# A change to a kernel

A Trainium2 kernel in Tile. Each change is traced through the code before it is run; then its result is given, and at the end why.

## The inputs

The reference program's inputs, by name, type and shape:

~~~text
x: float32 [2, 128, 64, 64]
L0_conv_embed_w: float32 [128, 128]
L0_conv_embed_b: float32 [128]
L0_conv_outc_w: float32 [128, 128]
L0_conv_outc_b: float32 [128]
L0_conv_ln_g: float32 [2, 128]
L0_conv_ln_b: float32 [2, 128]
L0_conv_in_w: float32 [2, 512, 128]
L0_conv_conv_w: float32 [2, 256, 1, 4]
L0_conv_conv_b: float32 [2, 256]
L0_conv_xproj_w: float32 [2, 40, 256]
L0_conv_dtproj_w: float32 [2, 256, 8]
L0_conv_dtproj_b: float32 [2, 256]
L0_conv_A_log: float32 [2, 256, 16]
L0_conv_ssm_D: float32 [2, 256]
L0_conv_mout_w: float32 [2, 128, 256]
L0_conv_ffn_w1: float32 [2, 512, 128]
L0_conv_ffn_b1: float32 [2, 512]
L0_conv_ffn_w2: float32 [2, 128, 512]
L0_conv_ffn_b2: float32 [2, 128]
L1_conv_Wq: float32 [128, 128, 3, 3]
L1_conv_bq: float32 [128]
L1_conv_Wk: float32 [128, 128, 3, 3]
L1_conv_bk: float32 [128]
L1_conv_Wv: float32 [128, 128, 3, 3]
L1_conv_bv: float32 [128]
L1_conv_Wo: float32 [128, 128, 1, 1]
L1_conv_bo: float32 [128]
L2_conv_wq: float32 [128, 128]
L2_conv_bq: float32 [128]
L2_conv_wk: float32 [128, 128]
L2_conv_bk: float32 [128]
L2_conv_wv: float32 [128, 128]
L2_conv_bv: float32 [128]
L2_conv_gamma: float32 [1]
L3_conv_conv_w: float32 [4, 128, 128, 3, 3]
L3_conv_conv_b: float32 [4, 128]
L3_conv_attn_in_w: float32 [384, 128]
L3_conv_attn_in_b: float32 [384]
L3_conv_attn_out_w: float32 [128, 128]
L3_conv_attn_out_b: float32 [128]
L3_conv_ln_g: float32 [128]
L3_conv_ln_b: float32 [128]
L3_conv_fus_w: float32 [128, 512]
L3_conv_fus_b: float32 [128]
~~~

## The kernel

This version passes the check below. Parts that the changes do not touch are left out, as marked.

~~~python
from contextlib import ExitStack
import concourse.bass as bass
from concourse import mybir
from concourse._compat import with_exitstack
F32 = mybir.dt.float32
AF = mybir.ActivationFunctionType
ALU = mybir.AluOpType
AX = mybir.AxisListType
PSUM = bass.MemoryType.PSUM
ACT = mybir.EngineType.Activation
B, C, H, W = 2, 128, 64, 64
N = H * W
P = 128
CH = 512
NCH = N // CH
RPC = CH // W
NL = 2
DS = 16
DI = 2 * C
NJ = DI // P
R = (C + 15) // 16
NX = R + 2 * DS
KC = 4
NH = 8
HD = C // NH
SCALES = (1, 2, 4, 8)
NS = len(SCALES)
LN_EPS = 1e-5
EXP_LN_SET = "natural_log_exp_and_others"
K_ID, K_CM, K_HS, K_VS, K_ONE = 0, 128, 256, 512, 528
NK = 656
_VEC = [("embed_b", 1), ("outc_b", 1)]
# ... lines 33 to 41 left out
VEC, NV = {}, 0
# ... lines 43 to 45 left out
WL_IN, WL_XP, WL_MO, WL_W1, WL_W2 = 0, 512, 592, 848, 1360
NWL = 1872
WS_O, WS_Q, WS_K, WS_V, WS_IN, WS_OUT, WS_FUS = 0, 128, 256, 384, 512, 896, 1024
NWS = 1536
@with_exitstack
def tile_conv_seq(ctx: ExitStack, tc, x, consts, vecs, wemb, wlay, wconv, wdt, wqkv, wsmall, wms, out):
    nc = tc.nc
    kp = ctx.enter_context(tc.tile_pool(name="const", bufs=1))
    kc = kp.tile([P, NK], F32, name="kc")
    vec = kp.tile([P, NV], F32, name="vec")
    we = kp.tile([P, 2, C], F32, name="we")
    ws = kp.tile([P, NWS], F32, name="ws")
    xt = kp.tile([P, B, H + 2, W + 2], F32, name="xt")
    nc.sync.dma_start(kc, consts)
    nc.sync.dma_start(vec, vecs)
    nc.sync.dma_start(we, wemb)
    def xv(b, c):
        return xt[:, b, 1 + c * RPC : 1 + (c + 1) * RPC, 1 : W + 1]
    def rows(ap):
        return ap.rearrange("p (h w) -> p h w", w=W)
    for b in range(B):
# ... lines 67 to 73 left out
    cm = kc[:, K_CM : K_CM + P]
    ones = kc[:, K_ONE : K_ONE + P]
    def v1(name, i=0):
        return vec[:, VEC[name] + i : VEC[name] + i + 1]
    def pick(row, k, m=P):
        return ident[:k, row : row + 1].to_broadcast([k, m])
    def layer_norm(n, src, centred, dst, g, beta, sp, mm, mmtag, stat, stattag):
        var = stat.tile([8, CH], F32, name="var", tag=stattag)
        for i in range(n):
            pc = mm.tile([P, CH], F32, name="pc", tag=mmtag)
            nc.tensor.matmul(pc, lhsT=cm, rhs=src(i), start=True, stop=True)
            nc.vector.tensor_copy(centred(i), pc)
            sq = sp.tile([P, CH], F32, name="sq", tag="sq", bufs=2)
            nc.scalar.activation(sq, pc, AF.Square)
            at = K_VS + 8 - i
            nc.tensor.matmul(var[:n], lhsT=kc[:, at : at + n], rhs=sq, start=(i == 0), stop=(i == n - 1))
        ve = sp.tile([8, CH], F32, name="ve", tag="ve", bufs=1)
        nc.vector.tensor_scalar(ve[:n], var[:n], LN_EPS, None, ALU.add)
        rs = sp.tile([8, CH], F32, name="rs", tag="rs", bufs=1)
        nc.scalar.activation(rs[:n], ve[:n], AF.Ln)
        nc.scalar.activation(rs[:n], rs[:n], AF.Exp, scale=-0.5)
        nt = sp.tile([8, CH], F32, name="nt", tag="sq", bufs=2)
        nc.vector.tensor_tensor(nt[:n], rs[:n], rs[:n], ALU.mult)
        nc.vector.tensor_tensor(nt[:n], nt[:n], ve[:n], ALU.mult)
        nc.vector.tensor_scalar(nt[:n], nt[:n], -0.5, 1.5, ALU.mult, ALU.add)
        nc.vector.tensor_tensor(rs[:n], rs[:n], nt[:n], ALU.mult)
        for i in range(n):
            pr = mm.tile([P, CH], F32, name="pr", tag=mmtag)
            nc.tensor.matmul(pr, lhsT=pick(i, n), rhs=rs[:n], start=True, stop=True)
            nc.vector.scalar_tensor_tensor(dst(i), centred(i), g, pr, ALU.mult, ALU.mult)
            nc.vector.tensor_scalar(dst(i), dst(i), beta, None, ALU.add)
    with ExitStack() as s, tc.manual_schedule(engines={ACT}):
        wp = s.enter_context(tc.tile_pool(name="l0w", bufs=1))
        sp = s.enter_context(tc.tile_pool(name="l0s", bufs=1))
        mm = s.enter_context(tc.tile_pool(name="l0mm", bufs=2, space=PSUM))
        bc = s.enter_context(tc.tile_pool(name="l0bc", bufs=2, space=PSUM))
        dap = s.enter_context(tc.tile_pool(name="l0da", bufs=3, space=PSUM))
        yp = s.enter_context(tc.tile_pool(name="l0y", bufs=1, space=PSUM))
        sel = wp.tile([P, 32], F32, name="sel")
        nc.vector.tensor_reduce(sel, ident.rearrange("p (q m) -> p m q", q=4), AX.X, ALU.add)
        fsel = wp.tile([P, 4, 4, 32], F32, name="fsel")
        for g in range(4):
            nc.vector.tensor_copy(fsel[:, g], ident[:, 32 * g : 32 * g + 32].unsqueeze(1).to_broadcast([P, 4, 32]))
        bsel = wp.tile([NX, 2 * DS, 32], F32, name="bsel")
        nc.vector.tensor_copy(bsel, ident[:NX, R:NX].unsqueeze(2).to_broadcast([NX, 2 * DS, 32]))
        def four(g):
            return fsel[:, g].rearrange("p q d -> p (q d)")
        def rep(at):
            return bsel[:, at : at + 4].rearrange("p q d -> p (q d)")
        nc.scalar.preload_act_table_set(EXP_LN_SET)
        wl, wu, wd, am = [], [], [], []
        for l in range(NL):
            w = wp.tile([P, NWL], F32, name=f"wl{l}")
            nc.sync.dma_start(w, wlay[l])
            cw = sp.tile([P, KC, DI], F32, name="cw", tag="h", bufs=6)
            nc.sync.dma_start(cw.rearrange("p k d -> p (k d)"), wconv[l : l + 1, :].to_broadcast([P, KC * DI]))
            d = wp.tile([R, DI], F32, name=f"wd{l}")
            nc.sync.dma_start(d, wdt[l])
            u = wp.tile([P, KC, DI], F32, name=f"wu{l}")
            for k in range(KC):
                nc.vector.tensor_tensor(u[:, k, :], w[:, WL_IN : WL_IN + DI], cw[:, k, :], ALU.mult)
            an = wp.tile([P, NJ * DS], F32, name=f"an{l}")
            nc.scalar.activation(an, vec[:, VEC[f"A_log{l}"] : VEC[f"A_log{l}"] + NJ * DS], AF.Exp)
            nc.vector.tensor_scalar(an, an, -1.0, None, ALU.mult)
            a = wp.tile([P, NJ, 4, 4], F32, name=f"am{l}")
            for g in range(4):
                pa = mm.tile([P, NJ, DS], F32, name="pa", tag="mm")
# ... lines 141 to 147 left out
        for b in range(B):
            def tv(c, b=b):
                return xv(b, c)
            for c in range(NCH):
                pe = mm.tile([P, CH], F32, name="pe", tag="mm")
                nc.tensor.matmul(pe, lhsT=we[:, 0, :], rhs=tv(c), start=True, stop=True)
                nc.scalar.activation(tv(c), rows(pe), AF.Identity, bias=v1("embed_b"))
            for l in range(NL):
                w, u_w, d_w, a_l = wl[l], wu[l], wd[l], am[l]
                g, beta = v1(f"ln_g{l}"), v1(f"ln_b{l}")
                xn = sp.tile([P, KC - 1 + N], F32, name="xn", tag="xn")
                nc.gpsimd.memset(xn[:, : KC - 1], 0.0)
                def xc(c, xn=xn):
                    return xn[:, KC - 1 + c * CH : KC - 1 + (c + 1) * CH]
                layer_norm(NCH, tv, xc, xc, g, beta, sp, bc, "bc", mm, "mm")
                carry = sp.tile([P, NJ, 4, 4], F32, name="carry", tag="carry", bufs=2)
                nc.gpsimd.memset(carry, 0.0)
                us, zs, dts, dtus, bcs = {}, {}, {}, {}, {}
                def project(c):
                    us[c] = sp.tile([P, NJ, CH], F32, name="u", tag="u", bufs=2)
                    zs[c] = sp.tile([P, NJ, CH], F32, name="z", tag="z", bufs=2)
                    for j in range(NJ):
                        pu = mm.tile([P, CH], F32, name="pu", tag="mm")
                        for k in range(KC):
                            nc.tensor.matmul(
                                pu, lhsT=u_w[:, k, j * P : (j + 1) * P], rhs=xn[:, c * CH + k : c * CH + k + CH],
                                start=(k == 0), stop=(k == KC - 1),
                            )
                        nc.scalar.activation(us[c][:, j, :], pu, AF.Silu, bias=v1(f"conv_b{l}", j))
                        pz = mm.tile([P, CH], F32, name="pz", tag="mm")
                        at = WL_IN + DI + j * P
                        nc.tensor.matmul(pz, lhsT=w[:, at : at + P], rhs=xc(c), start=True, stop=True)
                        nc.scalar.activation(zs[c][:, j, :], pz, AF.Silu)
                    nc.scalar.preload_act_table_set(EXP_LN_SET)
                def prepare(c):
                    pd = mm.tile([NX, CH], F32, name="pd", tag="mm")
                    for j in range(NJ):
                        at = WL_XP + j * NX
                        nc.tensor.matmul(pd, lhsT=w[:, at : at + NX], rhs=us[c][:, j, :], start=(j == 0), stop=(j == NJ - 1))
                    dbl = sp.tile([NX, CH], F32, name="dbl", tag="dbl", bufs=2)
                    nc.scalar.copy(dbl, pd)
                    bcs[c] = dbl
                    dt = dts[c] = sp.tile([P, NJ, CH], F32, name="dt", tag="dt", bufs=2)
                    dtu = dtus[c] = sp.tile([P, NJ, CH], F32, name="dtu", tag="dtu", bufs=2)
                    e = sp.tile([P, NJ, CH], F32, name="e", tag="e")
                    w1 = sp.tile([P, NJ, CH], F32, name="w1", tag="w1")
                    for j in range(NJ):
                        pt = mm.tile([P, CH], F32, name="pt", tag="mm")
                        nc.tensor.matmul(pt, lhsT=d_w[:, j * P : (j + 1) * P], rhs=dbl[:R], start=True, stop=True)
                        nc.scalar.activation(e[:, j, :], pt, AF.Abs, bias=v1(f"dt_b{l}", j))
                        nc.vector.tensor_scalar(dt[:, j, :], pt, v1(f"dt_b{l}", j), 0.0, ALU.add, ALU.max)
                    nc.scalar.activation(e, e, AF.Exp, scale=-1.0)
                    nc.vector.tensor_scalar(w1, e, 1.0, None, ALU.add)
                    nc.vector.scalar_tensor_tensor(e, w1, 1.0, e, ALU.subtract, ALU.subtract)
                    nc.vector.tensor_tensor(dt, dt, e, ALU.subtract)
                    nc.scalar.activation(w1, w1, AF.Ln)
                    nc.vector.tensor_tensor(dt, dt, w1, ALU.add)
                    nc.vector.tensor_tensor(dtu, dt, us[c], ALU.mult)
                def spread_bc(c):
                    dbl = bcs.pop(c)
                    for i, name in enumerate(("bb", "cb")):
                        o = sp.tile([P, 4, CH], F32, name=name, tag=name)
                        for m in range(4):
                            pb = mm.tile([P, CH], F32, name="pb", tag="mm")
                            nc.tensor.matmul(pb, lhsT=rep(i * DS + 4 * m), rhs=dbl, start=True, stop=True)
                            nc.scalar.copy(o[:, m, :], pb)
                        bcs[c, i] = o
                def scan(c, between):
                    dt, dtu, bb, cb = dts.pop(c), dtus.pop(c), bcs.pop((c, 0)), bcs.pop((c, 1))
                    u, z = us.pop(c), zs.pop(c)
                    for j in range(NJ):
                        py = yp.tile([P, CH], F32, name="py", tag="y")
                        hs = []
                        for g in range(4):
                            pdt = bc.tile([P, CH], F32, name="pdt", tag="bc")
                            nc.tensor.matmul(pdt, lhsT=four(g), rhs=dt[:, j, :], start=True, stop=True)
                            pdu = bc.tile([P, CH], F32, name="pdu", tag="bc")
                            nc.tensor.matmul(pdu, lhsT=four(g), rhs=dtu[:, j, :], start=True, stop=True)
                            h = sp.tile([P, 4, CH], F32, name="h", tag="h", bufs=6)
                            hs.append(h)
                            nc.vector.tensor_tensor(h, bb, pdu.unsqueeze(1).to_broadcast([P, 4, CH]), ALU.mult)
                            for m in range(4):
                                da = dap.tile([P, CH], F32, name="da", tag="da")
                                nc.scalar.activation(da, pdt, AF.Exp, scale=a_l[:, j, g, m : m + 1])
                                nc.vector.tensor_tensor_scan(h[:, m, :], da, h[:, m, :], carry[:, j, g, m : m + 1], ALU.mult, ALU.add)
                            nc.gpsimd.tensor_copy(carry[:, j, g, :].unsqueeze(2), h[:, :, CH - 1 : CH])
                            nc.gpsimd.tensor_tensor(h, h, cb, ALU.mult)
                            between(4 * j + g)
                        for m in range(4):
                            for g in range(4):
                                nc.tensor.matmul(
                                    py[32 * g : 32 * g + 32, :], lhsT=sel, rhs=hs[g][:, m, :], start=(m == 0), stop=(m == 3),
                                    tile_position=(0, 32 * g),
                                )
                        nc.vector.scalar_tensor_tensor(u[:, j, :], u[:, j, :], v1(f"ssm_D{l}", j), py, ALU.mult, ALU.add)
                    nc.gpsimd.tensor_tensor(z, z, u, ALU.mult)
                    po = mm.tile([P, CH], F32, name="po", tag="mm")
                    for j in range(NJ):
                        at = WL_MO + j * P
                        nc.tensor.matmul(po, lhsT=w[:, at : at + P], rhs=z[:, j, :], start=(j == 0), stop=(j == NJ - 1))
                    nc.vector.tensor_tensor(tv(c), tv(c), rows(po), ALU.add)
                project(0)
                prepare(0)
                spread_bc(0)
                for c in range(NCH):
                    def between(i, c=c):
                        if c + 1 < NCH and i == 2:
                            project(c + 1)
                        if c + 1 < NCH and i == 4:
                            prepare(c + 1)
                    scan(c, between)
                    if c + 1 < NCH:
                        spread_bc(c + 1)
                x2 = sp.tile([P, KC - 1 + N], F32, name="x2", tag="xn")
                def x2v(c, x2=x2):
                    return x2[:, KC - 1 + c * CH : KC - 1 + (c + 1) * CH]
                layer_norm(NCH, tv, x2v, x2v, g, beta, sp, bc, "bc", mm, "mm")
                for c in range(NCH):
                    hid = [sp.tile([P, 2, CH], F32, name=f"hid{i}", tag="uz"[i], bufs=2) for i in range(2)]
                    for f in range(4):
                        ph = dap.tile([P, CH], F32, name="ph", tag="da")
                        at = WL_W1 + f * P
                        nc.tensor.matmul(ph, lhsT=w[:, at : at + P], rhs=x2v(c), start=True, stop=True)
                        nc.scalar.activation(hid[f // 2][:, f % 2, :], ph, AF.Gelu, bias=v1(f"ffn_b1{l}", f))
                    pf = mm.tile([P, CH], F32, name="pf", tag="mm")
                    for f in range(4):
                        at = WL_W2 + f * P
                        nc.tensor.matmul(pf, lhsT=w[:, at : at + P], rhs=hid[f // 2][:, f % 2, :], start=(f == 0), stop=(f == 3))
                    nc.vector.scalar_tensor_tensor(tv(c), rows(pf), v1(f"ffn_b2{l}"), tv(c), ALU.add, ALU.add)
                nc.scalar.preload_act_table_set(EXP_LN_SET)
            for c in range(NCH):
                xr = sp.tile([P, CH], F32, name="xr", tag="e" if c % 2 else "w1")
                nc.sync.dma_start(xr, x[b, :, c * RPC : (c + 1) * RPC, :].rearrange("c h w -> c (h w)"))
                po = mm.tile([P, CH], F32, name="po2", tag="mm")
                nc.tensor.matmul(po, lhsT=we[:, 1, :], rhs=tv(c), start=True, stop=True)
                nc.vector.scalar_tensor_tensor(tv(c), rows(po), v1("outc_b"), rows(xr), ALU.add, ALU.add)
    wbig = ctx.enter_context(tc.tile_pool(name="wbig", bufs=1))
    wq = wbig.tile([P, 3, 9, C], F32, name="wq", tag="wbig")
    nc.sync.dma_start(wq, wqkv)
    nc.sync.dma_start(ws, wsmall)
    QG = 256
    with ExitStack() as s:
        sp = s.enter_context(tc.tile_pool(name="ats", bufs=1))
        pss = s.enter_context(tc.tile_pool(name="atps", bufs=2, space=PSUM))
        pst = s.enter_context(tc.tile_pool(name="atpt", bufs=2, space=PSUM))
        psa = s.enter_context(tc.tile_pool(name="atpa", bufs=1, space=PSUM))
        psm = s.enter_context(tc.tile_pool(name="atpm", bufs=1, space=PSUM))
        def attention(b, project, biases, scale, finish):
            q = sp.tile([P, N], F32, name="q", tag="q")
            k = sp.tile([P, N], F32, name="k", tag="k")
            vt = sp.tile([P, N // P, C], F32, name="vt", tag="vt")
            for which in (1, 2, 0):
                for c2 in range(NCH // 2):
                    pp = pss.tile([P, 2, CH], F32, name="pp", tag="s")
# ... lines 302 to 307 left out
                    vs = sp.tile([P, 2, CH], F32, name="vs", tag="vs", bufs=1)
                    nc.scalar.activation(vs, pp, AF.Identity, bias=biases[which])
                    for i in range(2):
                        pt = pst.tile([P, 4, P], F32, name="pvt", tag="t")
# ... lines 312 to 315 left out
            for grp in range(N // QG):
                pts = [sp.tile([P, 4, QG], F32, name="pt", tag="pt", bufs=10) for _ in range(NCH)]
                rec = sp.tile([P, 2], F32, name="rec", tag="rec", bufs=2)
                for it in range(QG // P):
                    qa = grp * QG + it * P
                    sc = sp.tile([P, N], F32, name="sc", tag="sc", bufs=3)
                    mx = sp.tile([P, NCH // 2], F32, name="mx", tag="mx", bufs=3)
                    for c2 in range(NCH // 2):
                        pq = pss.tile([P, 2, CH], F32, name="pq", tag="s")
# ... lines 325 to 329 left out
                    nm = sp.tile([P, 1], F32, name="nm", tag="nm", bufs=3)
                    nc.vector.tensor_reduce(nm, mx, AX.X, ALU.max)
                    nc.vector.tensor_scalar(nm, nm, -scale, None, ALU.mult)
                    sm = sp.tile([P, 1], F32, name="sm", tag="sm", bufs=3)
                    nc.scalar.activation(sc, sc, AF.Exp, bias=nm, scale=scale, accum_out=sm)
                    nc.vector.reciprocal(rec[:, it : it + 1], sm)
                    for c in range(NCH):
                        pt = pst.tile([P, 4, P], F32, name="ptt", tag="t")
# ... lines 338 to 341 left out
                po = psa.tile([P, QG], F32, name="po", tag="acc")
                for jt in range(N // P):
                    nc.tensor.matmul(po, lhsT=vt[:, jt, :], rhs=pts[jt // 4][:, jt % 4, :], start=(jt == 0), stop=(jt == N // P - 1))
                pr = psm.tile([P, QG], F32, name="pr", tag="m")
                for it in range(QG // P):
                    dg = sp.tile([P, P], F32, name="dg", tag="dg", bufs=2)
                    nc.vector.tensor_scalar(dg, ident, rec[:, it : it + 1], None, ALU.mult)
                    nc.tensor.matmul(pr[:, it * P : (it + 1) * P], lhsT=ones, rhs=dg, start=True, stop=True)
                rb = sp.tile([P, QG], F32, name="rb", tag="rb", bufs=2)
                nc.scalar.copy(rb, pr)
                on = sp.tile([P, QG], F32, name="on", tag="on", bufs=2)
                nc.vector.tensor_tensor(on, po, rb, ALU.mult)
                finish(grp, on)
        def xg(b, grp):
            r = QG // W
            return xt[:, b, 1 + grp * r : 1 + (grp + 1) * r, 1 : W + 1]
        for b in range(B):
            def project(which, c, ps, b=b):
                for tap in range(9):
                    dy, dx = divmod(tap, 3)
                    rhs = xt[:, b, c * RPC + dy : (c + 1) * RPC + dy, dx : dx + W]
                    nc.tensor.matmul(ps, lhsT=wq[:, which, tap, :], rhs=rhs, start=(tap == 0), stop=(tap == 8))
            def finish(grp, on, b=b):
                p2 = psm.tile([P, QG], F32, name="p2", tag="m")
                nc.tensor.matmul(p2, lhsT=ws[:, WS_O : WS_O + C], rhs=on, start=True, stop=True)
                nc.vector.scalar_tensor_tensor(xg(b, grp), rows(p2), v1("bo1"), xg(b, grp), ALU.add, ALU.add)
            attention(b, project, [v1("bq1"), v1("bk1"), v1("bv1")], float(C) ** -0.5, finish)
        wm = wbig.tile([P, NS, 9, C], F32, name="wm", tag="wbig")
        nc.sync.dma_start(wm, wms)
        for b in range(B):
            def project(which, c, ps, b=b):
                at = WS_Q + which * C
                nc.tensor.matmul(ps, lhsT=ws[:, at : at + C], rhs=xv(b, c), start=True, stop=True)
            def finish(grp, on, b=b):
                nc.vector.scalar_tensor_tensor(xg(b, grp), rows(on), v1("gamma"), xg(b, grp), ALU.mult, ALU.add)
            attention(b, project, [v1("bq2"), v1("bk2"), v1("bv2")], 1.0, finish)
    with ExitStack() as s:
        sp = s.enter_context(tc.tile_pool(name="mss", bufs=1))
        mm = s.enter_context(tc.tile_pool(name="msmm", bufs=3, space=PSUM))
        st = s.enter_context(tc.tile_pool(name="msst", bufs=1, space=PSUM))
        pbp = s.enter_context(tc.tile_pool(name="mspb", bufs=2, space=PSUM))
        pac = s.enter_context(tc.tile_pool(name="mspa", bufs=2, space=PSUM))
        spread = sp.tile([P, NS, NS, P], F32, name="spread")
# ... lines 385 to 389 left out
        for b in range(B):
            up, dif = {}, {}
            prev, off, cnt = xt[:, b], 1, 1
            for si in range(1, NS):
                sc_ = SCALES[si]
                hh = H // sc_
                t1 = sp.tile([P, 2 * hh, hh], F32, name=f"t1_{si}", tag="prod", bufs=2)
                sm = sp.tile([P, hh, hh], F32, name=f"sm_{si}", tag=f"sum{si}")
# ... lines 398 to 400 left out
                xs = sp.tile([P, hh + 2, hh + 2], F32, name=f"xs_{si}", tag=f"xs{si}")
# ... lines 402 to 404 left out
                fl = sp.tile([P, hh, hh], F32, name=f"fl_{si}", tag="res")
                rn = min(hh, CH // hh)
                for r0 in range(0, hh, rn):
                    pc = mm.tile([P, CH], F32, name="pcs", tag="mm")
# ... lines 409 to 418 left out
                df = sp.tile([P, hh - 1, hh], F32, name=f"df_{si}", tag="prod", bufs=2)
                nc.vector.tensor_tensor(df, fl[:, 1:, :], fl[:, : hh - 1, :], ALU.subtract)
                ru = up[si] = sp.tile([P, H, hh], F32, name=f"ru_{si}", tag=f"ru{si}")
# ... lines 422 to 428 left out
                dc = dif[si] = sp.tile([P, H, hh - 1], F32, name=f"dc_{si}", tag=f"dc{si}")
                nc.vector.tensor_tensor(dc, ru[:, :, 1:], ru[:, :, : hh - 1], ALU.subtract)
            def features(c):
                f = sp.tile([P, NS, CH], F32, name="f", tag="f", bufs=2)
                pf = mm.tile([P, CH], F32, name="pf0", tag="mm")
# ... lines 434 to 451 left out
                for m in range(3):
                    o = sp.tile([P, NS, CH], F32, name=f"qkv{m}", tag=f"qkv{m}", bufs=2 if m == 2 else 1)
                    for si in range(NS):
                        pq = mm.tile([P, CH], F32, name="pqkv", tag="mm")
# ... lines 456 to 460 left out
            def mix(c, f, qkv):
                q, k, v = qkv
                psc = pac.tile([P, CH], F32, name="psc", tag="acc")
                for si in range(NS):
                    pr = sp.tile([P, NS, CH], F32, name="prod", tag="prod", bufs=2)
# ... lines 466 to 472 left out
                ssb = sp.tile([P, CH], F32, name="ssb", tag="sq", bufs=2)
                nc.scalar.copy(ssb, psc)
                pt = mm.tile([P, CH], F32, name="pst", tag="mm")
# ... lines 476 to 479 left out
                mx = sp.tile([P, g4], F32, name="mx4", tag="mx4")
                nc.vector.tensor_reduce(mx, ptv, AX.X, ALU.max)
                ex = sp.tile([P, g4, NS], F32, name="ex", tag="ex")
                nc.vector.tensor_tensor(ex, ptv, mx.unsqueeze(2).to_broadcast([P, g4, NS]), ALU.subtract)
                nc.scalar.activation(ex, ex, AF.Exp, scale=float(HD) ** -0.5)
                sm = sp.tile([P, g4], F32, name="sm4", tag="sm4")
# ... lines 486 to 489 left out
                pb = mm.tile([P, CH], F32, name="ptb", tag="mm")
                for a in range(4):
                    nc.tensor.transpose(pb[:, a * P : (a + 1) * P], exf[:, a * P : (a + 1) * P], ident)
                at_ = sp.tile([P, CH], F32, name="at", tag="at")
                nc.scalar.copy(at_, pb)
                res = sp.tile([P, NS, CH], F32, name="res", tag="res", bufs=1)
                for si in range(NS):
                    po = pac.tile([P, CH], F32, name="po3", tag="acc")
                    for ti in range(NS):
                        pw = pbp.tile([P, CH], F32, name="pw", tag="pb")
                        nc.tensor.matmul(pw, lhsT=spread[:, si, ti, :], rhs=at_, start=True, stop=True)
                        ov = sp.tile([P, CH], F32, name="ov", tag="ov", bufs=3)
# ... lines 502 to 504 left out
                def rv(i):
                    return res[:, i, :]
                layer_norm(NS, rv, rv, rv, v1("ln_g3"), v1("ln_b3"), sp, mm, "mm", st, "stat")
                pf = pac.tile([P, CH], F32, name="pfus", tag="acc")
# ... lines 509 to 511 left out
                ot = sp.tile([P, CH], F32, name="ot", tag="ot", bufs=2)
# ... lines 513 to 522 left out
    def cols(a):
        a = a.reshape(-1, P, *a.shape[1:])
        return np.moveaxis(a, 1, 0).reshape(P, -1)
# ... lines 526 to 528 left out
        for name, key in (
            ("ln_g", "ln_g"), ("ln_b", "ln_b"), ("conv_b", "conv_b"), ("dt_b", "dtproj_b"), ("ssm_D", "ssm_D"),
            ("ffn_b1", "ffn_b1"), ("ffn_b2", "ffn_b2"), ("A_log", "A_log"),
        ):
# ... lines 533 to 569 left out
_ORDER = ["x", "consts", "vecs", "wemb", "wlay", "wconv", "wdt", "wqkv", "wsmall", "wms"]
def kernel(**inputs):
# ... lines 572 to 578 left out
    for name in _ORDER:
        a = np.ascontiguousarray(laid[name])
        arrays[f"in_{name}"] = a
        args.append(nc.dram_tensor(f"in_{name}", a.shape, mybir.dt.from_np(a.dtype), kind="ExternalInput").ap())
    args.append(nc.dram_tensor("out_0", (B, C, H, W), F32, kind="ExternalOutput").ap())
# ... lines 584 to 588 left out
~~~

## The check

Each version is built for the chip and then run in the instruction-level simulator with its race detector on. The run must end, and the outputs must be finite and agree with the reference within bounds. A version can fail by a data race, a semaphore race, a deadlock, NaN or inf, wrong values, a read of memory that it has not written, or a refusal by the build. The simulator fills memory that was never written with NaN and refuses most reads of bytes that still belong to an earlier tile. Tile gives a tile its slot at its first write; tiles of one tag take their slots in the order in which the code first writes them, while other ready work may be reordered; a deadlock over slots is found when the kernel is built.

## Change 1, to the kernel above

~~~diff
--- before.py
+++ after.py
@@ -26,6 +26,7 @@
 SCALES = (1, 2, 4, 8)
 NS = len(SCALES)
 LN_EPS = 1e-5
+BCB = 2
 EXP_LN_SET = "natural_log_exp_and_others"
 K_ID, K_CM, K_HS, K_VS, K_ONE = 0, 128, 256, 512, 528
 NK = 656
@@ -102,12 +103,12 @@
             nc.tensor.matmul(pr, lhsT=pick(i, n), rhs=rs[:n], start=True, stop=True)
             nc.vector.scalar_tensor_tensor(dst(i), centred(i), g, pr, ALU.mult, ALU.mult)
             nc.vector.tensor_scalar(dst(i), dst(i), beta, None, ALU.add)
-    with ExitStack() as s, tc.manual_schedule(engines={ACT}):
+    with ExitStack() as s, tc.manual_schedule():
         wp = s.enter_context(tc.tile_pool(name="l0w", bufs=1))
         sp = s.enter_context(tc.tile_pool(name="l0s", bufs=1))
         mm = s.enter_context(tc.tile_pool(name="l0mm", bufs=2, space=PSUM))
-        bc = s.enter_context(tc.tile_pool(name="l0bc", bufs=2, space=PSUM))
-        dap = s.enter_context(tc.tile_pool(name="l0da", bufs=3, space=PSUM))
+        bc = s.enter_context(tc.tile_pool(name="l0bc", bufs=3, space=PSUM))
+        dap = s.enter_context(tc.tile_pool(name="l0da", bufs=2, space=PSUM))
         yp = s.enter_context(tc.tile_pool(name="l0y", bufs=1, space=PSUM))
         sel = wp.tile([P, 32], F32, name="sel")
         nc.vector.tensor_reduce(sel, ident.rearrange("p (q m) -> p m q", q=4), AX.X, ALU.add)
@@ -145,142 +146,299 @@
             wl.append(w), wu.append(u), wd.append(d), am.append(a)
         for c in range(NCH):
             nc.sync.dma_start(xv(1, c), x[1, :, c * RPC : (c + 1) * RPC, :])
-        for b in range(B):
-            def tv(c, b=b):
-                return xv(b, c)
-            for c in range(NCH):
-                pe = mm.tile([P, CH], F32, name="pe", tag="mm")
-                nc.tensor.matmul(pe, lhsT=we[:, 0, :], rhs=tv(c), start=True, stop=True)
-                nc.scalar.activation(tv(c), rows(pe), AF.Identity, bias=v1("embed_b"))
-            for l in range(NL):
-                w, u_w, d_w, a_l = wl[l], wu[l], wd[l], am[l]
-                g, beta = v1(f"ln_g{l}"), v1(f"ln_b{l}")
-                xn = sp.tile([P, KC - 1 + N], F32, name="xn", tag="xn")
-                nc.gpsimd.memset(xn[:, : KC - 1], 0.0)
-                def xc(c, xn=xn):
-                    return xn[:, KC - 1 + c * CH : KC - 1 + (c + 1) * CH]
-                layer_norm(NCH, tv, xc, xc, g, beta, sp, bc, "bc", mm, "mm")
-                carry = sp.tile([P, NJ, 4, 4], F32, name="carry", tag="carry", bufs=2)
-                nc.gpsimd.memset(carry, 0.0)
-                us, zs, dts, dtus, bcs = {}, {}, {}, {}, {}
-                def project(c):
-                    us[c] = sp.tile([P, NJ, CH], F32, name="u", tag="u", bufs=2)
-                    zs[c] = sp.tile([P, NJ, CH], F32, name="z", tag="z", bufs=2)
-                    for j in range(NJ):
-                        pu = mm.tile([P, CH], F32, name="pu", tag="mm")
-                        for k in range(KC):
-                            nc.tensor.matmul(
-                                pu, lhsT=u_w[:, k, j * P : (j + 1) * P], rhs=xn[:, c * CH + k : c * CH + k + CH],
-                                start=(k == 0), stop=(k == KC - 1),
-                            )
-                        nc.scalar.activation(us[c][:, j, :], pu, AF.Silu, bias=v1(f"conv_b{l}", j))
-                        pz = mm.tile([P, CH], F32, name="pz", tag="mm")
-                        at = WL_IN + DI + j * P
-                        nc.tensor.matmul(pz, lhsT=w[:, at : at + P], rhs=xc(c), start=True, stop=True)
-                        nc.scalar.activation(zs[c][:, j, :], pz, AF.Silu)
-                    nc.scalar.preload_act_table_set(EXP_LN_SET)
-                def prepare(c):
-                    pd = mm.tile([NX, CH], F32, name="pd", tag="mm")
-                    for j in range(NJ):
-                        at = WL_XP + j * NX
-                        nc.tensor.matmul(pd, lhsT=w[:, at : at + NX], rhs=us[c][:, j, :], start=(j == 0), stop=(j == NJ - 1))
-                    dbl = sp.tile([NX, CH], F32, name="dbl", tag="dbl", bufs=2)
-                    nc.scalar.copy(dbl, pd)
-                    bcs[c] = dbl
-                    dt = dts[c] = sp.tile([P, NJ, CH], F32, name="dt", tag="dt", bufs=2)
-                    dtu = dtus[c] = sp.tile([P, NJ, CH], F32, name="dtu", tag="dtu", bufs=2)
-                    e = sp.tile([P, NJ, CH], F32, name="e", tag="e")
-                    w1 = sp.tile([P, NJ, CH], F32, name="w1", tag="w1")
-                    for j in range(NJ):
-                        pt = mm.tile([P, CH], F32, name="pt", tag="mm")
-                        nc.tensor.matmul(pt, lhsT=d_w[:, j * P : (j + 1) * P], rhs=dbl[:R], start=True, stop=True)
-                        nc.scalar.activation(e[:, j, :], pt, AF.Abs, bias=v1(f"dt_b{l}", j))
-                        nc.vector.tensor_scalar(dt[:, j, :], pt, v1(f"dt_b{l}", j), 0.0, ALU.add, ALU.max)
-                    nc.scalar.activation(e, e, AF.Exp, scale=-1.0)
-                    nc.vector.tensor_scalar(w1, e, 1.0, None, ALU.add)
-                    nc.vector.scalar_tensor_tensor(e, w1, 1.0, e, ALU.subtract, ALU.subtract)
-                    nc.vector.tensor_tensor(dt, dt, e, ALU.subtract)
-                    nc.scalar.activation(w1, w1, AF.Ln)
-                    nc.vector.tensor_tensor(dt, dt, w1, ALU.add)
-                    nc.vector.tensor_tensor(dtu, dt, us[c], ALU.mult)
-                def spread_bc(c):
-                    dbl = bcs.pop(c)
-                    for i, name in enumerate(("bb", "cb")):
-                        o = sp.tile([P, 4, CH], F32, name=name, tag=name)
-                        for m in range(4):
-                            pb = mm.tile([P, CH], F32, name="pb", tag="mm")
-                            nc.tensor.matmul(pb, lhsT=rep(i * DS + 4 * m), rhs=dbl, start=True, stop=True)
-                            nc.scalar.copy(o[:, m, :], pb)
-                        bcs[c, i] = o
-                def scan(c, between):
-                    dt, dtu, bb, cb = dts.pop(c), dtus.pop(c), bcs.pop((c, 0)), bcs.pop((c, 1))
-                    u, z = us.pop(c), zs.pop(c)
-                    for j in range(NJ):
-                        py = yp.tile([P, CH], F32, name="py", tag="y")
-                        hs = []
-                        for g in range(4):
-                            pdt = bc.tile([P, CH], F32, name="pdt", tag="bc")
-                            nc.tensor.matmul(pdt, lhsT=four(g), rhs=dt[:, j, :], start=True, stop=True)
-                            pdu = bc.tile([P, CH], F32, name="pdu", tag="bc")
-                            nc.tensor.matmul(pdu, lhsT=four(g), rhs=dtu[:, j, :], start=True, stop=True)
-                            h = sp.tile([P, 4, CH], F32, name="h", tag="h", bufs=6)
-                            hs.append(h)
-                            nc.vector.tensor_tensor(h, bb, pdu.unsqueeze(1).to_broadcast([P, 4, CH]), ALU.mult)
-                            for m in range(4):
-                                da = dap.tile([P, CH], F32, name="da", tag="da")
-                                nc.scalar.activation(da, pdt, AF.Exp, scale=a_l[:, j, g, m : m + 1])
-                                nc.vector.tensor_tensor_scan(h[:, m, :], da, h[:, m, :], carry[:, j, g, m : m + 1], ALU.mult, ALU.add)
-                            nc.gpsimd.tensor_copy(carry[:, j, g, :].unsqueeze(2), h[:, :, CH - 1 : CH])
-                            nc.gpsimd.tensor_tensor(h, h, cb, ALU.mult)
-                            between(4 * j + g)
-                        for m in range(4):
-                            for g in range(4):
-                                nc.tensor.matmul(
-                                    py[32 * g : 32 * g + 32, :], lhsT=sel, rhs=hs[g][:, m, :], start=(m == 0), stop=(m == 3),
-                                    tile_position=(0, 32 * g),
-                                )
-                        nc.vector.scalar_tensor_tensor(u[:, j, :], u[:, j, :], v1(f"ssm_D{l}", j), py, ALU.mult, ALU.add)
-                    nc.gpsimd.tensor_tensor(z, z, u, ALU.mult)
-                    po = mm.tile([P, CH], F32, name="po", tag="mm")
-                    for j in range(NJ):
-                        at = WL_MO + j * P
-                        nc.tensor.matmul(po, lhsT=w[:, at : at + P], rhs=z[:, j, :], start=(j == 0), stop=(j == NJ - 1))
-                    nc.vector.tensor_tensor(tv(c), tv(c), rows(po), ALU.add)
-                project(0)
-                prepare(0)
-                spread_bc(0)
-                for c in range(NCH):
-                    def between(i, c=c):
-                        if c + 1 < NCH and i == 2:
-                            project(c + 1)
-                        if c + 1 < NCH and i == 4:
-                            prepare(c + 1)
-                    scan(c, between)
-                    if c + 1 < NCH:
-                        spread_bc(c + 1)
-                x2 = sp.tile([P, KC - 1 + N], F32, name="x2", tag="xn")
-                def x2v(c, x2=x2):
-                    return x2[:, KC - 1 + c * CH : KC - 1 + (c + 1) * CH]
-                layer_norm(NCH, tv, x2v, x2v, g, beta, sp, bc, "bc", mm, "mm")
-                for c in range(NCH):
-                    hid = [sp.tile([P, 2, CH], F32, name=f"hid{i}", tag="uz"[i], bufs=2) for i in range(2)]
-                    for f in range(4):
-                        ph = dap.tile([P, CH], F32, name="ph", tag="da")
-                        at = WL_W1 + f * P
-                        nc.tensor.matmul(ph, lhsT=w[:, at : at + P], rhs=x2v(c), start=True, stop=True)
-                        nc.scalar.activation(hid[f // 2][:, f % 2, :], ph, AF.Gelu, bias=v1(f"ffn_b1{l}", f))
-                    pf = mm.tile([P, CH], F32, name="pf", tag="mm")
-                    for f in range(4):
-                        at = WL_W2 + f * P
-                        nc.tensor.matmul(pf, lhsT=w[:, at : at + P], rhs=hid[f // 2][:, f % 2, :], start=(f == 0), stop=(f == 3))
-                    nc.vector.scalar_tensor_tensor(tv(c), rows(pf), v1(f"ffn_b2{l}"), tv(c), ALU.add, ALU.add)
-                nc.scalar.preload_act_table_set(EXP_LN_SET)
-            for c in range(NCH):
-                xr = sp.tile([P, CH], F32, name="xr", tag="e" if c % 2 else "w1")
+        items = [(b, l, c) for b in range(B) for l in range(NL) for c in range(NCH)]
+        NI, NST, NSL = len(items), 8, 32
+        st = [{} for _ in items]
+        carries = {}
+        prev_xn = [None]
+        def has(i):
+            return 0 <= i < NI
+        def vl(name, i, k=0):
+            return v1(f"{name}{items[i][1]}", k)
+        def tv(i):
+            b, _, c = items[i]
+            return xv(b, c)
+        def mmt(name, p=P):
+            return mm.tile([p, CH], F32, name=name, tag="mm")
+        def embed(i):
+            if items[i][1] == 0:
+                st[i]["pe"] = mmt("pe")
+                nc.tensor.matmul(st[i]["pe"], lhsT=we[:, 0, :], rhs=tv(i), start=True, stop=True)
+        def embed_out(i):
+            if items[i][1] == 0:
+                nc.scalar.activation(tv(i), rows(st[i].pop("pe")), AF.Identity, bias=v1("embed_b"))
+        def ln_centre(w, k, i):
+            pc = w["pc", k] = mmt("pc")
+            nc.tensor.matmul(pc, lhsT=cm, rhs=tv(i), start=True, stop=True)
+        def ln_square(w, k, i):
+            if "sq" not in w:
+                w["sq"] = sp.tile([P, 2, CH], F32, name="sq", tag="tmp", bufs=2)
+                w["cen"] = sp.tile([P, 2, CH], F32, name="cen", tag="tmp", bufs=2)
+            pc = w.pop(("pc", k))
+            nc.scalar.activation(w["sq"][:, k, :], pc, AF.Square)
+            nc.scalar.copy(w["cen"][:, k, :], pc)
+        def ln_var(w, n):
+            var = w["var"] = mmt("var", 2)
+            for k in range(n):
+                at = K_VS + 8 - k
+                nc.tensor.matmul(var[:n], lhsT=kc[:, at : at + n], rhs=w["sq"][:, k, :], start=(k == 0), stop=(k == n - 1))
+        def ln_eps(w, n):
+            w["ve"] = sp.tile([2, CH], F32, name="ve", tag="ve")
+            nc.vector.tensor_scalar(w["ve"][:n], w.pop("var")[:n], LN_EPS, None, ALU.add)
+        def ln_rs(w, n):
+            w["rs"] = sp.tile([2, CH], F32, name="rs", tag="rs")
+            nc.scalar.activation(w["rs"][:n], w["ve"][:n], AF.Ln)
+            nc.scalar.activation(w["rs"][:n], w["rs"][:n], AF.Exp, scale=-0.5)
+        def ln_newton(w, n):
+            rs, ve = w["rs"][:n], w["ve"][:n]
+            nt = sp.tile([2, CH], F32, name="nt", tag="nt")
+            nc.gpsimd.tensor_tensor(nt[:n], rs, rs, ALU.mult)
+            nc.gpsimd.tensor_tensor(nt[:n], nt[:n], ve, ALU.mult)
+            nc.gpsimd.tensor_scalar(nt[:n], nt[:n], -0.5, 1.5, ALU.mult, ALU.add)
+            nc.gpsimd.tensor_tensor(rs, rs, nt[:n], ALU.mult)
+        def ln_spread(w, k, n):
+            w["pr", k] = mmt("pr")
+            nc.tensor.matmul(w["pr", k], lhsT=pick(k, n), rhs=w["rs"][:n], start=True, stop=True)
+        def ln_scale(w, k, i):
+            cen = w["cen"][:, k, :]
+            nc.vector.scalar_tensor_tensor(cen, cen, vl("ln_g", i), w.pop(("pr", k)), ALU.mult, ALU.mult)
+        def ln_shift(w, k, i, second):
+            if second:
+                dst = st[i]["x2"] = sp.tile([P, CH], F32, name="x2", tag="x2")
+            else:
+                xn = st[i]["xn"] = sp.tile([P, KC - 1 + CH], F32, name="xn", tag="xn", bufs=2)
+                if items[i][2] == 0:
+                    nc.gpsimd.memset(xn[:, : KC - 1], 0.0)
+                else:
+                    nc.gpsimd.tensor_copy(xn[:, : KC - 1], prev_xn[0][:, CH : CH + KC - 1])
+                prev_xn[0] = xn
+                dst = xn[:, KC - 1 :]
+            nc.scalar.activation(dst, w["cen"][:, k, :], AF.Identity, bias=vl("ln_b", i))
+        def pu_taps(i, j, ks):
+            w = st[i]
+            if ks[0] == 0:
+                if j == 0:
+                    w["u"] = sp.tile([P, NJ, CH], F32, name="u", tag="u", bufs=2)
+                    w["z"] = sp.tile([P, NJ, CH], F32, name="z", tag="z", bufs=2)
+                w["pu"] = mmt("pu")
+            for k in ks:
+                nc.tensor.matmul(
+                    w["pu"], lhsT=wu[items[i][1]][:, k, j * P : (j + 1) * P], rhs=w["xn"][:, k : k + CH],
+                    start=(k == 0), stop=(k == KC - 1),
+                )
+        def pu_out(i, j):
+            nc.scalar.activation(st[i]["u"][:, j, :], st[i].pop("pu"), AF.Identity, bias=vl("conv_b", i, j))
+        def pz_mm(i, j):
+            at = WL_IN + DI + j * P
+            st[i]["pz"] = mmt("pz")
+            nc.tensor.matmul(st[i]["pz"], lhsT=wl[items[i][1]][:, at : at + P], rhs=st[i]["xn"][:, KC - 1 :], start=True, stop=True)
+        def pz_out(i, j):
+            nc.scalar.copy(st[i]["z"][:, j, :], st[i].pop("pz"))
+        def silu(i):
+            for k in "uz":
+                nc.scalar.activation(st[i][k], st[i][k], AF.Silu)
+            nc.scalar.preload_act_table_set(EXP_LN_SET)
+        def xproj(i):
+            w = st[i]
+            pd = w["pd"] = mmt("pd", NX)
+            for j in range(NJ):
+                at = WL_XP + j * NX
+                nc.tensor.matmul(pd, lhsT=wl[items[i][1]][:, at : at + NX], rhs=w["u"][:, j, :], start=(j == 0), stop=(j == NJ - 1))
+        def xproj_out(i):
+            st[i]["dbl"] = sp.tile([NX, CH], F32, name="dbl", tag="dbl")
+            nc.scalar.copy(st[i]["dbl"], st[i].pop("pd"))
+        def dtproj(i, j):
+            st[i]["pt", j] = mmt("pt")
+            nc.tensor.matmul(st[i]["pt", j], lhsT=wd[items[i][1]][:, j * P : (j + 1) * P], rhs=st[i]["dbl"][:R], start=True, stop=True)
+        def dt_abs(i, j):
+            w = st[i]
+            if j == 0:
+                w["e"] = sp.tile([P, NJ, CH], F32, name="e", tag="tmp", bufs=2)
+                w["dt"] = sp.tile([P, NJ, CH], F32, name="dt", tag="dt", bufs=2)
+            pt = w.pop(("pt", j))
+            nc.scalar.activation(w["e"][:, j, :], pt, AF.Abs, bias=vl("dt_b", i, j))
+            nc.vector.tensor_scalar(w["dt"][:, j, :], pt, vl("dt_b", i, j), 0.0, ALU.add, ALU.max)
+        def dt_exp(i):
+            w = st[i]
+            nc.scalar.activation(w["e"], w["e"], AF.Exp, scale=-1.0)
+        def dt_one(i):
+            w = st[i]
+            w["w1"] = sp.tile([P, NJ, CH], F32, name="w1", tag="tmp", bufs=2)
+            nc.scalar.activation(w["w1"], w["e"], AF.Identity, bias=one)
+        def dt_rest(i):
+            w = st[i]
+            nc.vector.scalar_tensor_tensor(w["e"], w["w1"], 1.0, w["e"], ALU.subtract, ALU.subtract)
+            nc.scalar.activation(w["w1"], w["w1"], AF.Ln)
+        def dt_sum(i):
+            w = st[i]
+            nc.vector.tensor_tensor(w["dt"], w["dt"], w["e"], ALU.subtract)
+        def dt_end(i):
+            w = st[i]
+            w["dtu"] = sp.tile([P, NJ, CH], F32, name="dtu", tag="dtu")
+            nc.gpsimd.tensor_tensor(w["dt"], w["dt"], w["w1"], ALU.add)
+            nc.gpsimd.tensor_tensor(w["dtu"], w["dt"], w["u"], ALU.mult)
+        def bc_mm(i, q, m):
+            w = st[i]
+            if m == 0:
+                w["bc", q] = sp.tile([P, 4, CH], F32, name=("bb", "cb")[q], tag=("bb", "cb")[q], bufs=BCB)
+            w["pb"] = mmt("pb")
+            nc.tensor.matmul(w["pb"], lhsT=rep(q * DS + 4 * m), rhs=w["dbl"], start=True, stop=True)
+            nc.scalar.copy(w["bc", q][:, m, :], w.pop("pb"))
+        def spread_dt(g):
+            i, s_ = divmod(g, NST)
+            pdt = st[i]["pdt", s_] = bc.tile([P, CH], F32, name="pdt", tag="bc")
+            nc.tensor.matmul(pdt, lhsT=four(s_ % 4), rhs=st[i]["dt"][:, s_ // 4, :], start=True, stop=True)
+        def spread_dtu(g):
+            i, s_ = divmod(g, NST)
+            pdu = st[i]["pdu", s_] = bc.tile([P, CH], F32, name="pdu", tag="bc")
+            nc.tensor.matmul(pdu, lhsT=four(s_ % 4), rhs=st[i]["dtu"][:, s_ // 4, :], start=True, stop=True)
+        def times_b(g):
+            i, s_ = divmod(g, NST)
+            h = st[i]["h", s_] = sp.tile([P, 4, CH], F32, name="h", tag="h", bufs=6)
+            pdu = st[i].pop(("pdu", s_))
+            nc.vector.tensor_tensor(h, st[i]["bc", 0], pdu.unsqueeze(1).to_broadcast([P, 4, CH]), ALU.mult)
+        def decay(t):
+            g, m = divmod(t, 4)
+            i, s_ = divmod(g, NST)
+            j, gg = divmod(s_, 4)
+            da = st[i]["da", s_, m] = dap.tile([P, CH], F32, name="da", tag="da")
+            nc.scalar.activation(da, st[i]["pdt", s_], AF.Exp, scale=am[items[i][1]][:, j, gg, m : m + 1])
+        def scan(t):
+            g, m = divmod(t, 4)
+            i, s_ = divmod(g, NST)
+            j, gg = divmod(s_, 4)
+            b, l, c = items[i]
+            if (b, l) not in carries:
+                carries[b, l] = sp.tile([P, NJ, 4, 4], F32, name="carry", tag="carry", bufs=2)
+                nc.gpsimd.memset(carries[b, l], 0.0)
+            h, da = st[i]["h", s_], st[i].pop(("da", s_, m))
+            nc.vector.tensor_tensor_scan(h[:, m, :], da, h[:, m, :], carries[b, l][:, j, gg, m : m + 1], ALU.mult, ALU.add)
+            if m == 3:
+                nc.gpsimd.tensor_copy(carries[b, l][:, j, gg, :].unsqueeze(2), h[:, :, CH - 1 : CH])
+                nc.gpsimd.tensor_tensor(h, h, st[i]["bc", 1], ALU.mult)
+        def y_pair(g):
+            i, s_ = divmod(g, NST)
+            j, gg = divmod(s_, 4)
+            if gg == 0:
+                st[i]["py", j] = yp.tile([P, CH], F32, name="py", tag="y")
+            py = st[i]["py", j]
+            for m in range(4):
+                for k in range(2):
+                    r = 32 * (gg + k)
+                    nc.tensor.matmul(
+                        py[r : r + 32, :], lhsT=sel, rhs=st[i]["h", s_ + k][:, m, :], start=(m == 0), stop=(m == 3),
+                        tile_position=(0, r),
+                    )
+        def y_out(i, j):
+            u = st[i]["u"][:, j, :]
+            nc.vector.scalar_tensor_tensor(u, u, vl("ssm_D", i, j), st[i].pop(("py", j)), ALU.mult, ALU.add)
+        def gate(i):
+            nc.gpsimd.tensor_tensor(st[i]["z"], st[i]["z"], st[i]["u"], ALU.mult)
+        def mix_out(i):
+            po = st[i]["po"] = mmt("po")
+            for j in range(NJ):
+                at = WL_MO + j * P
+                nc.tensor.matmul(po, lhsT=wl[items[i][1]][:, at : at + P], rhs=st[i]["z"][:, j, :], start=(j == 0), stop=(j == NJ - 1))
+        def mix_add(i):
+            nc.vector.tensor_tensor(tv(i), tv(i), rows(st[i].pop("po")), ALU.add)
+        def ffn_up(i, f):
+            w = st[i]
+            if f == 0:
+                w["hid"] = sp.tile([P, 4, CH], F32, name="hid", tag="h", bufs=6)
+            ph = mmt("ph")
+            at = WL_W1 + f * P
+            nc.tensor.matmul(ph, lhsT=wl[items[i][1]][:, at : at + P], rhs=w["x2"], start=True, stop=True)
+            nc.scalar.activation(w["hid"][:, f, :], ph, AF.Identity, bias=vl("ffn_b1", i, f))
+        def gelu(i):
+            nc.scalar.activation(st[i]["hid"], st[i]["hid"], AF.Gelu)
+            nc.scalar.preload_act_table_set(EXP_LN_SET)
+        def ffn_down(i, fs):
+            if fs[0] == 0:
+                st[i]["pf"] = mmt("pf")
+            for f in fs:
+                at = WL_W2 + f * P
+                nc.tensor.matmul(st[i]["pf"], lhsT=wl[items[i][1]][:, at : at + P], rhs=st[i]["hid"][:, f, :], start=(f == 0), stop=(f == 3))
+        def ffn_add(i):
+            b, l, c = items[i]
+            if l == NL - 1:
+                xr = st[i]["xr"] = sp.tile([P, CH], F32, name="xr", tag="xr")
                 nc.sync.dma_start(xr, x[b, :, c * RPC : (c + 1) * RPC, :].rearrange("c h w -> c (h w)"))
-                po = mm.tile([P, CH], F32, name="po2", tag="mm")
-                nc.tensor.matmul(po, lhsT=we[:, 1, :], rhs=tv(c), start=True, stop=True)
-                nc.vector.scalar_tensor_tensor(tv(c), rows(po), v1("outc_b"), rows(xr), ALU.add, ALU.add)
+            nc.vector.scalar_tensor_tensor(tv(i), rows(st[i].pop("pf")), vl("ffn_b2", i), tv(i), ALU.add, ALU.add)
+        def out_mm(i):
+            if items[i][1] == NL - 1:
+                st[i]["po"] = mmt("po2")
+                nc.tensor.matmul(st[i]["po"], lhsT=we[:, 1, :], rhs=tv(i), start=True, stop=True)
+        def out_add(i):
+            if items[i][1] == NL - 1:
+                nc.vector.scalar_tensor_tensor(tv(i), rows(st[i].pop("po")), v1("outc_b"), rows(st[i].pop("xr")), ALU.add, ALU.add)
+            st[i].clear()
+        def background(i):
+            todo = [[] for _ in range(NSL)]
+            def at(t, f, *a):
+                todo[t].append((f, a))
+            n, p, q, r = i + 1, i - 1, i - 2, i + 2
+            if has(q):
+                at(3, gelu, q)
+                at(5, ffn_down, q, (0, 1))
+                at(6, ffn_down, q, (2, 3))
+                at(8, ffn_add, q)
+                at(10, out_mm, q)
+                at(13, out_add, q)
+            if has(n):
+                at(0, pu_taps, n, 0, (0, 1)), at(1, pu_taps, n, 0, (2, 3)), at(2, pu_out, n, 0)
+                at(2, pz_mm, n, 0), at(3, pz_out, n, 0)
+                at(4, pu_taps, n, 1, (0, 1)), at(5, pu_taps, n, 1, (2, 3)), at(6, pu_out, n, 1)
+                at(7, pz_mm, n, 1), at(8, pz_out, n, 1)
+                at(11, silu, n)
+                at(14, xproj, n), at(15, xproj_out, n)
+                at(16, dtproj, n, 0), at(16, dtproj, n, 1)
+                at(18, dt_abs, n, 0), at(18, dt_abs, n, 1)
+                at(20, dt_exp, n), at(21, dt_one, n), at(22, dt_rest, n), at(23, dt_sum, n), at(23, dt_end, n)
+                for m in range(4):
+                    at(22 + m, bc_mm, n, 0, m)
+                    at(26 + m, bc_mm, n, 1, m)
+            if has(p):
+                at(6, y_out, p, 1), at(6, gate, p)
+                at(9, mix_out, p), at(11, mix_add, p)
+            pair = [(k, second) for k, second in ((p, True), (r, False)) if has(k)]
+            if has(r):
+                at(9, embed, r), at(10, embed_out, r)
+            w, m = {}, len(pair)
+            for k, (it, second) in enumerate(pair):
+                at(12 + k, ln_centre, w, k, it)
+                at(13 + k, ln_square, w, k, it)
+                at(27, ln_spread, w, k, m), at(28, ln_scale, w, k, it)
+                at(29, ln_shift, w, k, it, second)
+            if pair:
+                at(15, ln_var, w, m), at(17, ln_eps, w, m), at(18, ln_rs, w, m), at(19, ln_newton, w, m)
+            if has(p):
+                for f in range(4):
+                    at(30 + f // 2, ffn_up, p, f)
+            if has(i):
+                at(23, y_out, i, 0)
+            return todo
+        one = wp.tile([P, 1], F32, name="one")
+        nc.gpsimd.memset(one, 1.0)
+        NG, NT = NI * NST, NI * NSL
+        for i in range(-2, NI + 2):
+            todo = background(i)
+            for t_ in range(NSL):
+                t = i * NSL + t_
+                g, m = divmod(t, 4)
+                if m == 0 and 0 <= g + 1 < NG:
+                    spread_dt(g + 1)
+                if m == 2 and 0 <= g + 1 < NG:
+                    spread_dtu(g + 1)
+                if m == 0 and g % 2 == 1 and 0 <= g - 3 < NG:
+                    y_pair(g - 3)
+                if 0 <= t + 2 < NT:
+                    decay(t + 2)
+                if 0 <= t < NT:
+                    scan(t)
+                if m == 3 and 0 <= g + 1 < NG:
+                    times_b(g + 1)
+                for f, a in todo[t_]:
+                    f(*a)
     wbig = ctx.enter_context(tc.tile_pool(name="wbig", bufs=1))
     wq = wbig.tile([P, 3, 9, C], F32, name="wq", tag="wbig")
     nc.sync.dma_start(wq, wqkv)
~~~

### Trace

1. The hunks, in order.
   - `BCB = 2` is new; it sets the buffer count of tags `bb` and `cb`.
   - `tc.manual_schedule(engines={ACT})` becomes `tc.manual_schedule()`.
   - Pool `l0bc` goes from 2 to 3 and `l0da` from 3 to 2 banks.
   - The per-layer loops become a software pipeline over `items` (32 of them), 32 slots `t_` per item. Tags: `mm`, `bc`, `da`, `y`, `tmp` (2), `ve`, `rs`, `nt`, `x2`, `xn` (2), `u` (2), `z` (2), `dbl`, `dt` (2), `dtu` (1), `bb`/`cb` (2), `h` (6), `carry` (2), `xr`.

2. PSUM: 2 (`mm`) + 3 (`bc`) + 2 (`da`) + 1 (`y`) = 8 tiles of [P, 512] fp32, 2 KiB each. The Trainium skill's PSUM page gives 8 banks of 2 KiB, so they fit exactly.

3. SBUF is tight, so it is added up in bytes.
   - Outer: kc 2624, we 1024, ws 6144, xt 34848, and vec, whose width comes partly from left-out lines. Counting about 104 columns gives 416 and a subtotal of 45056.
   - `l0w`: sel 128, fsel 2048, bsel 4096, wl 14976, wd 2048, wu 8192, an and am 512, one 32. Subtotal 32032.
   - `l0s`: tmp 8192, ve/rs/nt 6144, x2 2048, xn 4160, u and z 16384, dbl 2048, dt 8192, dtu 4096, bb and cb 32768, h 49152, carry 256, xr 2048. Subtotal 135488.
   - Total 212576 against about 208 KiB, of which about 212,800 bytes are usable. It fits by about 250 bytes if vec is as counted; the exact vec width is left out.

4. Order of the main loop. In each slot: `spread_dt`, `spread_dtu`, `y_pair`, `decay(t + 2)`, `scan(t)`, `times_b`, then `todo[t_]`. ACT was already held to code order; with no `engines` argument the evident reading is that every engine now is.

5. Tag `da`, 2 buffers: does `decay(t + 2)` ahead of `scan(t)` lock? ACT waits on DVE's `scan(t)`, which needs only `decay(t)`, issued two slots earlier. There is no cycle; ACT merely stalls.

6. Tag `bc`, 3 buffers. pdt(g+1) is written at 4g and pdu(g+1) at 4g+2. pdt(g) is last read by `decay(4g+3)`, issued at slot 4g+1, and pdu(g+1) by `times_b` at 4g+3. At most three are live, which closes it.

7. Tag `mm`, 2 buffers. At slot 16 var, pt0 and pt1 would be three. pt1 waits for `ln_eps` (slot 17, DVE), which needs only `ln_var` (slot 15) and scans whose decays were issued by slot 15. No cycle arises. At slot 10, with i=14, po, pe and po2 meet; `embed_out` or `mix_add` frees one without needing a later PE instruction.

8. Tag `h`, 6 buffers. h(g+1) comes at 4g+3; pairs are freed at slots 12, 20, 28 and 4 of the next item; hid lives from slot 30 to slot 6. The peak is 5 (h6, h7, hid, h8, h9 at slot 3). It fits.

9. Tag `tmp`, 2 buffers, holds four kinds of tile: `sq`, `cen`, `e`, `w1`. The writes and last reads in one period are:
   - `sq` and `cen`: first written by `ln_square` at slot 13. `sq` is last read by `ln_var` at 15. `cen` is read by `ln_scale` at 28 and by `nc.scalar.activation(dst, w["cen"][:, k, :], AF.Identity, ...)` in `ln_shift` at 29.
   - `e`: first written by `dt_abs` at 18, last read by `dt_sum` at 23.
   - `w1`: first written by `nc.scalar.activation(w["w1"], w["e"], AF.Identity, bias=one)` in `dt_one` at 21.

   Is there a slot for w1 at 21? The first trips decide.

10. Trip i=-2: n=-1 is no item and r=0, so `pair` is [(0, False)]. sq and cen take both slots at 13; there is no e or w1. cen is freed at slot 29. This trip runs through.

11. Trip i=-1: n=0 and r=1 are both items.
    - Slot 13: sq and cen of item 1 take both slots.
    - Slot 15: `ln_var` reads sq; one slot comes free.
    - Slot 18: e of item 0 takes it. The tag now holds cen and e.
    - Slot 21: `dt_one` must write w1, a third tile. Freeing e needs `dt_rest` and `dt_sum`, and `dt_rest` reads w1, so e cannot go first. Freeing cen needs `ln_shift` at slot 29, an ACT instruction behind `dt_one` in ACT's code order.

    ACT waits for a slot that only its own later instruction can free. This cycle rests on ACT's order alone, so no reading of the other engines' order removes it.

12. Could `cen` be let go earlier? `ln_scale` and `ln_shift` both use `w["cen"]` of the same dict, and the tile has no other copy. cen stays live to slot 29, and the cycle stands.

13. Tag `u`, 2 buffers. At i=1, u of item 2 is first written by `pu_out` at slot 2. u of item 1 is in use, and u of item 0 is read by `y_out(p, 1)` and `gate(p)` at slot 6. ACT therefore stalls at slot 2 and does not reach `decay(t + 2)` of slot 3, which makes the da for the scan at slot 5. DVE meets that scan before `y_out` at slot 6. In code order on DVE this is a second cycle.

14. Tag `z` has the same shape: `pz_out` at slot 3 waits for `mix_out(p)` at slot 9 on PE. PE gets there only past pdu writes whose bank needs ACT's later decays. This is a third cycle.

15. Tag `dtu`, 1 buffer: `dt_end` at slot 23 waits for `spread_dtu` at slot 26. That needs decays and scans up to slot 25 and no GpSimd work after 23. GpSimd only stalls.

16. Operand legality. The GpSimd instructions of `ln_newton`, `dt_end`, `gate` and the xn head copy touch only SBUF tiles, as the PSUM page demands. `one` is written by `memset` before the pipeline loop. `prev_xn` for c>0 is the previous item's xn, held by 2 buffers. `carries` is zeroed before the first scan of each (b, l). None of these faults.

17. Weighing. The tag `tmp` cycle is met first, in trip i=-1, before any scan, and holds on every schedule that keeps ACT in code order. The `u` and `z` cycles would follow at i=1. The space total is the only rival, since it would be refused at build, but the count fits. The forecast is a deadlock over slots, found when the kernel is built.

Verdict before the run: it deadlocks (chance of passing: 4 in 100).

### Result

The version deadlocked.

~~~text
DeadlockException: Deadlock detected!
Tile xr_4011 (needed by I-4012, InstDMACopy from kernel.py::365) is waiting for a slot of tag 'xr' (without tag= or offset=, a tile's tag is its name) of pool 'l0s' (bufs=1); all of that tag's slots are held by xr_3677.
Tile pb_302 (needed by I-303, InstMatmult from kernel.py::285) is waiting for a slot of tag 'mm' of pool 'l0mm' (bufs=2); all of that tag's slots are held by pb_292, pb_299.
Tile w1_287 (needed by I-288, InstActivation from kernel.py::267) is waiting for a slot of tag 'tmp' of pool 'l0s' (bufs=2); all of that tag's slots are held by cen_256, e_272.
If the tiles on a line above must be live at the same time, raise bufs= for their tag or give some of them another tag.
  line 742, in kernel: with tile.TileContext(nc) as tc:
~~~

## Trying a fix

Step 11 found this: `w1_287` is the third `tmp` tile, and `cen_256` and `e_272` hold `bufs=2`. `pb_302`, behind `pb_292` and `pb_299`, and `xr_4011`, behind `xr_3677`, follow from stalled ACT. Steps 13 and 14 name the same slip in `u` and `z`.

~~~diff
--- before.py
+++ after.py
@@ -127,5 +127,5 @@
             w = wp.tile([P, NWL], F32, name=f"wl{l}")
             nc.sync.dma_start(w, wlay[l])
-            cw = sp.tile([P, KC, DI], F32, name="cw", tag="h", bufs=6)
+            cw = sp.tile([P, KC, DI], F32, name="cw", tag="h", bufs=5)
             nc.sync.dma_start(cw.rearrange("p k d -> p (k d)"), wconv[l : l + 1, :].to_broadcast([P, KC * DI]))
             d = wp.tile([R, DI], F32, name=f"wd{l}")
@@ -173,6 +173,6 @@
         def ln_square(w, k, i):
             if "sq" not in w:
-                w["sq"] = sp.tile([P, 2, CH], F32, name="sq", tag="tmp", bufs=2)
-                w["cen"] = sp.tile([P, 2, CH], F32, name="cen", tag="tmp", bufs=2)
+                w["sq"] = sp.tile([P, 2, CH], F32, name="sq", tag="tmp", bufs=3)
+                w["cen"] = sp.tile([P, 2, CH], F32, name="cen", tag="tmp", bufs=3)
             pc = w.pop(("pc", k))
             nc.scalar.activation(w["sq"][:, k, :], pc, AF.Square)
@@ -254,5 +254,5 @@
             w = st[i]
             if j == 0:
-                w["e"] = sp.tile([P, NJ, CH], F32, name="e", tag="tmp", bufs=2)
+                w["e"] = sp.tile([P, NJ, CH], F32, name="e", tag="tmp", bufs=3)
                 w["dt"] = sp.tile([P, NJ, CH], F32, name="dt", tag="dt", bufs=2)
             pt = w.pop(("pt", j))
@@ -264,5 +264,5 @@
         def dt_one(i):
             w = st[i]
-            w["w1"] = sp.tile([P, NJ, CH], F32, name="w1", tag="tmp", bufs=2)
+            w["w1"] = sp.tile([P, NJ, CH], F32, name="w1", tag="tmp", bufs=3)
             nc.scalar.activation(w["w1"], w["e"], AF.Identity, bias=one)
         def dt_rest(i):
@@ -295,5 +295,5 @@
         def times_b(g):
             i, s_ = divmod(g, NST)
-            h = st[i]["h", s_] = sp.tile([P, 4, CH], F32, name="h", tag="h", bufs=6)
+            h = st[i]["h", s_] = sp.tile([P, 4, CH], F32, name="h", tag="h", bufs=5)
             pdu = st[i].pop(("pdu", s_))
             nc.vector.tensor_tensor(h, st[i]["bc", 0], pdu.unsqueeze(1).to_broadcast([P, 4, CH]), ALU.mult)
@@ -345,5 +345,5 @@
             w = st[i]
             if f == 0:
-                w["hid"] = sp.tile([P, 4, CH], F32, name="hid", tag="h", bufs=6)
+                w["hid"] = sp.tile([P, 4, CH], F32, name="hid", tag="h", bufs=5)
             ph = mmt("ph")
             at = WL_W1 + f * P
@@ -386,8 +386,8 @@
                 at(13, out_add, q)
             if has(n):
-                at(0, pu_taps, n, 0, (0, 1)), at(1, pu_taps, n, 0, (2, 3)), at(2, pu_out, n, 0)
-                at(2, pz_mm, n, 0), at(3, pz_out, n, 0)
-                at(4, pu_taps, n, 1, (0, 1)), at(5, pu_taps, n, 1, (2, 3)), at(6, pu_out, n, 1)
-                at(7, pz_mm, n, 1), at(8, pz_out, n, 1)
+                at(3, pu_taps, n, 0, (0, 1)), at(4, pu_taps, n, 0, (2, 3)), at(5, pu_out, n, 0)
+                at(5, pu_taps, n, 1, (0, 1)), at(6, pu_taps, n, 1, (2, 3)), at(7, pu_out, n, 1)
+                at(8, pz_mm, n, 0), at(9, pz_out, n, 0)
+                at(9, pz_mm, n, 1), at(10, pz_out, n, 1)
                 at(11, silu, n)
                 at(14, xproj, n), at(15, xproj_out, n)
@@ -399,6 +399,6 @@
                     at(26 + m, bc_mm, n, 1, m)
             if has(p):
-                at(6, y_out, p, 1), at(6, gate, p)
-                at(9, mix_out, p), at(11, mix_add, p)
+                at(4, y_out, p, 1), at(4, gate, p)
+                at(7, mix_out, p), at(9, mix_add, p)
             pair = [(k, second) for k, second in ((p, True), (r, False)) if has(k)]
             if has(r):
~~~

Three `tmp` buffers hold `cen`, `e` and `w1`. Slot 4 frees the old `u` before slot 5 writes the new one; slot 7 frees the old `z` before slot 9. Tag `h` peaks at five, so dropping one buffer saves 8192 bytes against 4096 added. The risk is the two `mm` banks around slots 5 to 10: each wait there ends without a later PE instruction. A hidden value fault remains possible. Chance of passing: 86 in 100.

The patched version passed the check.

The run confirms that the patched version builds and passes the check; it was not run on a chip. No run tested the hunks alone, so the moved `u` and `z` slots are not proven necessary. The patch cures the fault. It gives up one `h` buffer and narrows the room before `silu` at slot 11: `pu_taps` starts at slot 3 instead of 0, and `pz_out` ends at 10 instead of 8. Another cure for the `tmp` cycle alone is a separate one-buffer tag for `cen`; it adds the same 4096 bytes, so by step 3's count it also needs room from elsewhere.

## Why change 1 failed

The deciding rule comes from the check: a tile takes its slot at its first write, and a cycle over slots stops the build. ACT, kept in code order, may therefore not reach a first write whose slot is released by a later instruction of its own. Before the change `e` and `w1` each had a tag, apart from `sq`, and `layer_norm` kept its centred data in `xn` or `x2`, so these tiles did not compete for one tag's slots.

On a chip. The build stops while the instructions are being ordered, so no program exists and nothing reaches a chip.

The trace in hindsight. The forecast was right, and step 11 decided it.

Step 5, "needs only `decay(t)`", is false: the scan also reads `h` from `times_b` and `carries`. Its closing survives.

Step 14, "pdu writes whose bank needs ACT's later decays", is false. Taking the `z` wait alone at i=1, the pdu at slot 6 finds its bank free once `times_b` at slot 3 has run; PE first sticks at slot 7, where `pz_mm` needs a third `mm` tile while `pz` and `pu` await ACT. The cycle itself stands.

The `u` and `z` cycles of steps 13 and 14 were never reached in the failing run, and the patched version moves both first writes past the old tiles' last reads, so no run shows them. Step 4 guessed that the bare `manual_schedule()` holds every engine to code order; the `tmp` cycle needs this of ACT alone. Step 3 guessed the width of `vec`. By its counting the patched version takes 4096 bytes less, so its pass does not settle whether the first total fits.

To carry over. When a software pipeline puts tiles of several stages under one tag, list first write and last read per slot over a whole trip, including the ramp-up. Check that no engine kept in code order waits for a slot whose release needs, directly or through other engines, one of its own later instructions.
